# A change to a kernel

A Trainium2 kernel in Tile for eight cores. Each change is traced through the code before it is run; then its result is given, and at the end why.

## The inputs

From the reference program:

~~~python
kernel_name = 'mk_adj_resnorm_d2_adj_r2_4a912c'
~~~

The reference program's inputs, by name, type and shape, before any split over the cores:

~~~text
x: bfloat16 [5120, 64]
adj: bfloat16 [5120, 5120]
L0_gnn_W_u: bfloat16 [64, 64]
L0_gnn_diag_u: bfloat16 [2048]
L0_gnn_par_u: bfloat16 [2]
L0_gnn_W_i: bfloat16 [64, 64]
L0_gnn_diag_i: bfloat16 [3072]
L0_gnn_par_i: bfloat16 [2]
L0_gnn_ln_gamma: bfloat16 [64]
L0_gnn_ln_beta: bfloat16 [64]
L1_gnn_t: bfloat16 [1]
L1_gnn_B: bfloat16 [64, 64]
L1_gnn_W1: bfloat16 [65, 128]
L1_gnn_b1: bfloat16 [128]
L1_gnn_W2: bfloat16 [128, 64]
L1_gnn_b2: bfloat16 [64]
~~~

## The kernel

This version passes the check below.

~~~python
import concourse.bass as bass
import concourse.tile as tile
from concourse import mybir
from concourse.masks import make_identity
BF = mybir.dt.bfloat16
F32 = mybir.dt.float32
ALU = mybir.AluOpType
ACT = mybir.ActivationFunctionType
AX = mybir.AxisListType
N = 5120
D = 64
NC = 8
R = N // NC
P = 128
K = R // P
CB = R // P
T = N // P
NU = 2048
TU = NU // P
E1 = D + 1
PIECES = ((0,), (1, 2), (3, 4))
TAIL = ((0, 1, 2), (3, 4))
LEAD = 11
CHUNKS = (2, 3, 5, 5, 5, 5, 5, 5, 3, 2)
GATE = 3
def input_shard_spec():
    return {
        "adj": (None, ("core_a", "core_b", "hbm")),
        "x": (("core_a", "core_b", "hbm"), None),
    }
def kernel(tc, ins, outs):
    nc = tc.nc
    out = outs[0]
    x, adj = ins["x"], ins["adj"]
    groups = [list(range(NC))]
    with (
        tc.sbuf_pool(name="big", bufs=1) as big,
        tc.sbuf_pool(name="cst", bufs=1) as cst,
        tc.sbuf_pool(name="wk", bufs=1) as wk,
    ):
        nc.scalar.preload_act_table(ACT.Sqrt)
        xo = cst.tile([P, K, D], BF, name="xo")
        nc.sync.dma_start(out=xo[:], in_=x[:, :].rearrange("(k p) f -> p k f", p=P))
        w_sb = cst.tile([D, 2, D], BF, name="w_sb")
        dgr = cst.tile([T, P], BF, name="dgr")
        par = cst.tile([D, 2, 2], BF, name="par")
        nc.sync.dma_start(out=w_sb[:, 0, :], in_=ins["L0_gnn_W_u"][:, :])
        nc.sync.dma_start(out=w_sb[:, 1, :], in_=ins["L0_gnn_W_i"][:, :])
        nc.scalar.dma_start(out=dgr[0:TU, :], in_=ins["L0_gnn_diag_u"][:].rearrange("(t p) -> t p", p=P))
        nc.scalar.dma_start(out=dgr[TU:T, :], in_=ins["L0_gnn_diag_i"][:].rearrange("(t p) -> t p", p=P))
        nc.gpsimd.dma_start(out=par[:, 0, :], in_=ins["L0_gnn_par_u"][:].unsqueeze(0).broadcast_to([D, 2]))
        nc.gpsimd.dma_start(out=par[:, 1, :], in_=ins["L0_gnn_par_i"][:].unsqueeze(0).broadcast_to([D, 2]))
        a_sb = big.tile([P, T, R], BF, name="a_sb")
        a_view = adj[:, :].rearrange("(t p) c -> p t c", p=P)
        first = [sum(CHUNKS[:i]) for i in range(len(CHUNKS))]
        def load_a(i):
            nc.sync.dma_start(out=a_sb[:, first[i]:first[i] + CHUNKS[i], :], in_=a_view[:, first[i]:first[i] + CHUNKS[i], :])
        for i in range(GATE):
            load_a(i)
        ident = cst.tile([P, P], BF, name="ident")
        make_identity(nc, ident[:])
        eps = cst.tile([P, 1], F32, name="eps")
        nc.vector.memset(eps[:], 1e-5)
        pid_v = nc.vector.partition_id()
        pid_t = nc.tensor.partition_id()
        e_own = cst.tile([P, K, D], BF, name="e_own")
        e_sb = cst.tile([P, NC, K * D], BF, name="e_sb")
        at = big.tile([P, CB, T, P], BF, name="at")
        z_sb = cst.tile([P, CB, E1], BF, name="z_sb")
        nc.vector.memset(z_sb[:, :, D:E1], 1.0)
        bT = cst.tile([D, D], BF, name="bT")
        hb = cst.tile([P, 1], F32, name="hb")
        with (
            tc.psum_pool(name="pse", bufs=1) as pse,
            tc.psum_pool(name="psz", bufs=1) as psz,
            tc.psum_pool(name="pst", bufs=4) as pst,
        ):
            psx = pse.tile([P, 1024], BF, name="psx")
            xT = cst.tile([D, K, P], BF, name="xT")
            for k in range(K):
                nc.tensor.transpose(psx[0:D, k * P:(k + 1) * P], xo[:, k, :], ident[:])
            nc.scalar.copy(xT[:].rearrange("f k p -> f (k p)"), psx[0:D, 0:R])
            nc.tensor.transpose(psx[:, R:R + T], dgr[:, :], ident[0:T, 0:T])
            ws = cst.tile([D, 2], F32, name="ws")
            nc.vector.tensor_reduce(ws[:], w_sb[:], axis=AX.X, op=ALU.add)
            wm = cst.tile([D, 2, D], F32, name="wm")
            nc.vector.scalar_tensor_tensor(wm[:], ws[:].unsqueeze(2).broadcast_to([D, 2, D]), -1.0 / D, w_sb[:],
                                           op0=ALU.mult, op1=ALU.add)
            cpar = cst.tile([D, 2], F32, name="cpar")
            nc.vector.tensor_tensor(cpar[:], par[:, :, 0], par[:, :, 1], op=ALU.mult)
            w3 = cst.tile([D, 4 * D], BF, name="w3")
            for j, s in enumerate((0, 1, 1, 1)):
                nc.vector.tensor_scalar(w3[:, j * D:(j + 1) * D], wm[:, s, :], cpar[:, s:s + 1], None, op0=ALU.mult)
            pw = pse.tile([P, 512], F32, name="pw")
            for k in range(K):
                side = (pid_t * K + k) >> 4
                nc.tensor.matmul(pw[:, k * D:(k + 1) * D], lhsT=xT[:, k, :], rhs=w3[:, bass.ds(side * D, D)],
                                 start=True, stop=True)
            xs = cst.tile([P, K], F32, name="xs")
            nc.vector.tensor_reduce(xs[:], xo[:], axis=AX.X, op=ALU.add)
            xc = cst.tile([P, K, D], F32, name="xc")
            nc.vector.scalar_tensor_tensor(xc[:], xs[:].unsqueeze(2).broadcast_to([P, K, D]), -1.0 / D, xo[:],
                                           op0=ALU.mult, op1=ALU.add)
            dgc = cst.tile([P, K], F32, name="dgc")
            nc.vector.tensor_copy(dgc[:], psx[:, R:R + T][:, bass.ds(pid_v * K, K)])
            for k in range(K):
                nc.vector.scalar_tensor_tensor(e_own[:, k, :], pw[:, k * D:(k + 1) * D], dgc[:, k:k + 1], xc[:, k, :],
                                               op0=ALU.mult, op1=ALU.add)
            nc.vector.tensor_copy(a_sb[:, first[GATE], 0:1], e_own[:, K - 1, 0:1])
            with tc.collective(replica_groups=groups, shared_outs=[e_sb[:]], sems=1) as cc:
                (recv,) = cc.sems
                inc = cc.remote_dma_broadcast_einops(e_sb[:], e_own[:].rearrange("p k f -> p (k f)"), remote_sem=recv,
                                                     repeat="R p f -> S p R f")
                cc.wait_inc(recv, inc, acquire=[e_sb[:]])
            for i in range(GATE, len(CHUNKS)):
                load_a(i)
            vecs = cst.tile([P, 3, D], BF, name="vecs")
            for j, nm in enumerate(("L0_gnn_ln_gamma", "L0_gnn_ln_beta", "L1_gnn_b2")):
                nc.sync.dma_start(out=vecs[:, j, :], in_=ins[nm][:].unsqueeze(0).broadcast_to([P, D]))
            b_sb = cst.tile([D, D], BF, name="b_sb")
            nc.sync.dma_start(out=b_sb[:], in_=ins["L1_gnn_B"][:, :])
            w1 = cst.tile([D, P], BF, name="w1")
            nc.sync.dma_start(out=w1[:], in_=ins["L1_gnn_W1"][0:D, :])
            w1b = cst.tile([2, P], BF, name="w1b")
            nc.sync.dma_start(out=w1b[0:1, :], in_=ins["L1_gnn_W1"][D:D + 1, :])
            nc.sync.dma_start(out=w1b[1:2, :], in_=ins["L1_gnn_b1"][:].unsqueeze(0))
            tb = cst.tile([2, 1], BF, name="tb")
            nc.vector.memset(tb[:], 1.0)
            nc.sync.dma_start(out=tb[0:1, :], in_=ins["L1_gnn_t"][:].unsqueeze(0))
            w2 = cst.tile([P, D], BF, name="w2")
            nc.sync.dma_start(out=w2[:], in_=ins["L1_gnn_W2"][:, :])
            zp = psz.tile([P, CB, D], F32, name="zp")
            def transpose_tile(t):
                pt = pst.tile([P, CB, P], BF, name="pt")
                for c in range(CB):
                    nc.tensor.transpose(pt[:, c, :], a_sb[:, t, c * P:(c + 1) * P], ident[:])
                if t % 5 < 3:
                    nc.vector.tensor_copy(at[:, :, t, :], pt[:])
                else:
                    nc.scalar.copy(at[:, :, t, :], pt[:])
            def z_tile(t):
                for c in range(CB):
                    nc.tensor.matmul(zp[:, c, :], lhsT=a_sb[:, t, c * P:(c + 1) * P],
                                     rhs=e_sb[:, t // K, (t % K) * D:(t % K + 1) * D],
                                     start=(t == 0 and c == 0), stop=(t == T - 1), skip_group_check=True)
            done = 0
            for t in range(T):
                transpose_tile(t)
                while done < t + 1 and done < 2 * (t - LEAD):
                    z_tile(done)
                    done += 1
            while done < T:
                z_tile(done)
                done += 1
            nc.vector.tensor_copy(z_sb[:, 0:2, 0:D], zp[:, 0:2, :])
            nc.scalar.copy(z_sb[:, 2:CB, 0:D], zp[:, 2:CB, :])
            nc.tensor.transpose(psx[0:D, 0:D], b_sb[:], ident[0:D, 0:D])
            nc.vector.tensor_copy(bT[:], psx[0:D, 0:D])
            nc.tensor.matmul(pw[:, 0:1], lhsT=w1b[:], rhs=tb[:], start=True, stop=True)
            nc.vector.tensor_copy(hb[:], pw[:, 0:1])
        def bc(v, n):
            return v.unsqueeze(1).broadcast_to([P, n, D])
        res2 = wk.tile([P, K, D], F32, name="res2")
        nc.vector.scalar_tensor_tensor(res2[:], xo[:], 2.0, bc(vecs[:, 1, :], K), op0=ALU.mult, op1=ALU.add)
        hp = [wk.tile([P, NC, len(ks) * E1], BF, name=f"hp{i}") for i, ks in enumerate(PIECES)]
        hr = [wk.tile([P, NC, len(ks) * E1], BF, name=f"hr{i}") for i, ks in enumerate(PIECES)]
        gp = [wk.tile([P, NC, len(ks) * D], BF, name=f"gp{i}") for i, ks in enumerate(TAIL)]
        gr = [wk.tile([P, NC, len(ks) * D], BF, name=f"gr{i}") for i, ks in enumerate(TAIL)]
        fin = [wk.tile([P, NC, len(ks) * D], BF, name=f"fin{i}") for i, ks in enumerate(TAIL)]
        x1 = wk.tile([P, K, D], BF, name="x1")
        x1T = wk.tile([D, K, P], BF, name="x1T")
        xb = wk.tile([P, K, D], BF, name="xb")
        deg = wk.tile([P, K], F32, name="deg")
        y = wk.tile([P, K, D], F32, name="y")
        st = wk.tile([P, K, 6], F32, name="st")
        mv = wk.tile([P, 3, K, 2], F32, name="mv")
        sd = wk.tile([P, 3, K], F32, name="sd")
        rs = wk.tile([P, 3, K], F32, name="rs")
        sq = wk.tile([P, K, D], F32, name="sq")
        hg = wk.tile([P, K, D], F32, name="hg")
        base = wk.tile([P, K, D], BF, name="base")
        x1p = wk.tile([P, K, D], F32, name="x1p")
        hT = wk.tile([P, K, P], BF, name="hT")
        x2 = wk.tile([P, K, D], BF, name="x2")
        def rstd(j, lo, hi, var, scale):
            nc.scalar.activation(sd[:, j, lo:hi], var, ACT.Sqrt, bias=eps[:], scale=scale)
            nc.vector.reciprocal(rs[:, j, lo:hi], sd[:, j, lo:hi])
        def stats(j, k, src):
            nc.vector.bn_stats(out=st[:, k, :], in_=src)
            nc.vector.bn_aggr(out=mv[:, j, k, :], in_=st[:, k, :])
        with tc.psum_pool(name="msc", bufs=3) as msc:
            with tc.psum_pool(name="psh", bufs=4) as psh, \
                    tc.collective(replica_groups=groups, shared_outs=[h[:] for h in hr], sems=len(PIECES)) as cc:
                incs = []
                flip = True
                for i, ks in enumerate(PIECES):
                    n = len(ks)
                    step = min(512 // (n * E1), NC // 2)
                    for d0 in range(0, NC, step):
                        d1 = min(d0 + step, NC)
                        ph = psh.tile([P, 512], F32, name="ph")
                        for d in range(d0, d1):
                            for j, k in enumerate(ks):
                                o = ((d - d0) * n + j) * E1
                                for c in range(CB):
                                    nc.tensor.matmul(ph[:, o:o + E1], lhsT=at[:, c, d * K + k, :], rhs=z_sb[:, c, :],
                                                     start=(c == 0), stop=(c == CB - 1))
                        dst = hp[i][:, d0:d1, :].rearrange("p d f -> p (d f)")
                        if flip:
                            nc.vector.tensor_copy(dst, ph[:, 0:(d1 - d0) * n * E1])
                        else:
                            nc.scalar.copy(dst, ph[:, 0:(d1 - d0) * n * E1])
                        flip = not flip
                    incs.append(cc.remote_dma_broadcast_einops(hr[i][:], hp[i][:], remote_sem=cc.sems[i],
                                                               rearrange="R P S F -> S P R F"))
                for i in range(len(PIECES)):
                    cc.wait_inc(cc.sems[i], incs[i], acquire=[hr[i][:]])
            def hsum(i):
                n = len(PIECES[i])
                m = msc.tile([P, 512], F32, name="m")
                for r in range(NC):
                    nc.tensor.matmul(m[:, 0:n * E1], lhsT=ident[:], rhs=hr[i][:, r, :], start=(r == 0), stop=(r == NC - 1))
                return m[:, 0:n * E1].rearrange("p (k f) -> p k f", f=E1)
            def norms(i, hs):
                ks = PIECES[i]
                lo, hi = ks[0], ks[-1] + 1
                for j, k in enumerate(ks):
                    nc.scalar.activation(sq[:, k, :], hs[:, j, 0:D], ACT.Square, accum_out=mv[:, 0, k, 0:1])
                nc.vector.tensor_tensor(hg[:, lo:hi, :], hs[:, :, 0:D], bc(vecs[:, 0, :], hi - lo), op=ALU.mult)
                nc.vector.tensor_scalar(deg[:, lo:hi], hs[:, :, D], -1.0, None, op0=ALU.mult)
                rstd(0, lo, hi, mv[:, 0, lo:hi, 0], 1.0 / D)
                for k in ks:
                    nc.vector.scalar_tensor_tensor(y[:, k, :], hg[:, k, :], rs[:, 0, k:k + 1], res2[:, k, :],
                                                   op0=ALU.mult, op1=ALU.add)
                for k in ks:
                    stats(1, k, y[:, k, :])
                rstd(1, lo, hi, mv[:, 1, lo:hi, 1], 1.0)
                for k in ks:
                    nc.vector.tensor_scalar(x1[:, k, :], y[:, k, :], mv[:, 1, k, 0:1], rs[:, 1, k:k + 1],
                                            op0=ALU.subtract, op1=ALU.mult)
                nc.gpsimd.tensor_tensor(x1p[:, lo:hi, :], x1[:, lo:hi, :], bc(vecs[:, 2, :], hi - lo), op=ALU.add)
            def project(i):
                ks = PIECES[i]
                n, lo, hi = len(ks), ks[0], ks[-1] + 1
                m = msc.tile([P, 512], F32, name="m")
                pT = m[0:D, 256:256 + n * P // 2].bitcast(BF)
                for j, k in enumerate(ks):
                    nc.tensor.transpose(pT[:, j * P:(j + 1) * P], x1[:, k, :], ident[:])
                nc.vector.tensor_copy(x1T[:, lo:hi, :].rearrange("f k p -> f (k p)"), pT)
                for j, k in enumerate(ks):
                    nc.tensor.matmul(m[:, j * D:(j + 1) * D], lhsT=x1T[:, k, :], rhs=bT[:], start=True, stop=True)
                nc.scalar.copy(xb[:, lo:hi, :].rearrange("p k f -> p (k f)"), m[:, 0:n * D])
                for j, k in enumerate(ks):
                    nc.vector.scalar_tensor_tensor(x1p[:, k, :], m[:, j * D:(j + 1) * D], deg[:, k:k + 1], x1p[:, k, :],
                                                   op0=ALU.mult, op1=ALU.add)
            with tc.psum_pool(name="psg", bufs=1) as psg:
                acc = [psg.tile([P, NC, D], F32, name=f"acc{k}") for k in range(K)]
                def spread(k, cs):
                    for c in cs:
                        for d in range(NC):
                            nc.tensor.matmul(acc[k][:, d, :], lhsT=at[:, c, d * K + k, :], rhs=xb[:, c, :],
                                             start=(c == 0 and d == 0), stop=(c == CB - 1), skip_group_check=True)
                for i, ks in enumerate(PIECES):
                    norms(i, hsum(i))
                    project(i)
                    if i < len(PIECES) - 1:
                        for c in ks:
                            for k in range(K):
                                spread(k, (c,))
                with tc.collective(replica_groups=groups, shared_outs=[g[:] for g in gr], sems=2) as cc:
                    incs = []
                    for i, ks in enumerate(TAIL):
                        for j, k in enumerate(ks):
                            spread(k, PIECES[-1])
                            dst = gp[i][:].rearrange("p d (k f) -> p d k f", f=D)[:, :, j, :]
                            h = NC // 2
                            nc.vector.tensor_copy(dst[:, 0:h], acc[k][:, 0:h, :])
                            nc.scalar.copy(dst[:, h:], acc[k][:, h:, :])
                        incs.append(cc.remote_dma_broadcast_einops(gr[i][:], gp[i][:], remote_sem=cc.sems[i],
                                                                   rearrange="R P S F -> S P R F"))
                    for i in range(2):
                        cc.wait_inc(cc.sems[i], incs[i], acquire=[gr[i][:]])
                for lo, hi in ((0, 3), (3, 5)):
                    m = msc.tile([P, 512], F32, name="m")
                    w = (hi - lo) * P
                    nc.tensor.matmul(m[:, 0:w], lhsT=w1[:], rhs=x1T[:, lo:hi, :].rearrange("f k p -> f (k p)"),
                                     start=True, stop=True)
                    nc.scalar.activation(hT[:, lo:hi, :].rearrange("h k p -> h (k p)"), m[:, 0:w], ACT.Tanh, bias=hb[:])
                nc.scalar.preload_act_table(ACT.Sqrt)
                m = msc.tile([P, 512], F32, name="m")
                for k in range(K):
                    nc.tensor.matmul(m[:, k * D:(k + 1) * D], lhsT=hT[:, k, :], rhs=w2[:], start=True, stop=True)
                nc.vector.tensor_tensor(base[:].rearrange("p k f -> p (k f)"), m[:, 0:K * D],
                                        x1p[:].rearrange("p k f -> p (k f)"), op=ALU.add)
                with tc.collective(replica_groups=groups, shared_outs=[f[:] for f in fin], sems=2) as cc:
                    incs = []
                    for i, ks in enumerate(TAIL):
                        n, lo, hi = len(ks), ks[0], ks[-1] + 1
                        m = msc.tile([P, 512], F32, name="m")
                        nc.tensor.matmul(m[:, 0:n * D], lhsT=ident[:], rhs=base[:, lo:hi, :].rearrange("p k f -> p (k f)"),
                                         start=True, stop=False)
                        for r in range(NC):
                            nc.tensor.matmul(m[:, 0:n * D], lhsT=ident[:], rhs=gr[i][:, r, :],
                                             start=False, stop=(r == NC - 1))
                        for j, k in enumerate(ks):
                            stats(2, k, m[:, j * D:(j + 1) * D])
                        rstd(2, lo, hi, mv[:, 2, lo:hi, 1], 1.0)
                        for j, k in enumerate(ks):
                            nc.vector.tensor_scalar(x2[:, k, :], m[:, j * D:(j + 1) * D], mv[:, 2, k, 0:1],
                                                    rs[:, 2, k:k + 1], op0=ALU.subtract, op1=ALU.mult)
                        incs.append(cc.remote_dma_broadcast_einops(
                            fin[i][:], x2[:, lo:hi, :].rearrange("p k f -> p (k f)"), remote_sem=cc.sems[i],
                            repeat="R p f -> S p R f"))
                    for i in range(2):
                        cc.wait_inc(cc.sems[i], incs[i], acquire=[fin[i][:]])
        o_view = out[:, :].rearrange("(d k p) f -> p d k f", d=NC, p=P)
        for i, ks in enumerate(TAIL):
            for j, k in enumerate(ks):
                eng = nc.sync if k % 2 == 0 else nc.scalar
                eng.dma_start(out=o_view[:, :, k, :], in_=fin[i][:].rearrange("p d (k f) -> p d k f", f=D)[:, :, j, :])
~~~

## The check

Each version is built for the chip and then run in the instruction-level simulator with its race detector on. The run must end, and the outputs must be finite and agree with the reference within bounds. A version can fail by a data race, a semaphore race, a deadlock, NaN or inf, wrong values, a read of memory that it has not written, or a refusal by the build. The simulator fills memory that was never written with NaN and refuses most reads of bytes that still belong to an earlier tile. Tile gives a tile its slot at its first write; tiles of one tag take their slots in the order in which the code first writes them, while other ready work may be reordered; a deadlock over slots is found when the kernel is built.

## Change 1, to the kernel above

~~~diff
--- before.py
+++ after.py
@@ -18,11 +18,11 @@
 NU = 2048
 TU = NU // P
 E1 = D + 1
-PIECES = ((0,), (1, 2), (3, 4))
+HALF = NC // 2
 TAIL = ((0, 1, 2), (3, 4))
+CHUNKS = (2, 2, 3, 3, 3, 5, 5, 5, 5, 4, 2, 1)
+GATE = 5
 LEAD = 11
-CHUNKS = (2, 3, 5, 5, 5, 5, 5, 5, 3, 2)
-GATE = 3
 def input_shard_spec():
     return {
         "adj": (None, ("core_a", "core_b", "hbm")),
@@ -33,36 +33,37 @@
     out = outs[0]
     x, adj = ins["x"], ins["adj"]
     groups = [list(range(NC))]
+    q = tc.keep_in_program_order
     with (
         tc.sbuf_pool(name="big", bufs=1) as big,
         tc.sbuf_pool(name="cst", bufs=1) as cst,
         tc.sbuf_pool(name="wk", bufs=1) as wk,
     ):
-        nc.scalar.preload_act_table(ACT.Sqrt)
+        pid_t = nc.tensor.partition_id()
+        pid_v = nc.vector.partition_id()
+        ident = cst.tile([P, P], BF, name="ident")
+        make_identity(nc, ident[:])
         xo = cst.tile([P, K, D], BF, name="xo")
-        nc.sync.dma_start(out=xo[:], in_=x[:, :].rearrange("(k p) f -> p k f", p=P))
         w_sb = cst.tile([D, 2, D], BF, name="w_sb")
         dgr = cst.tile([T, P], BF, name="dgr")
         par = cst.tile([D, 2, 2], BF, name="par")
-        nc.sync.dma_start(out=w_sb[:, 0, :], in_=ins["L0_gnn_W_u"][:, :])
-        nc.sync.dma_start(out=w_sb[:, 1, :], in_=ins["L0_gnn_W_i"][:, :])
-        nc.scalar.dma_start(out=dgr[0:TU, :], in_=ins["L0_gnn_diag_u"][:].rearrange("(t p) -> t p", p=P))
-        nc.scalar.dma_start(out=dgr[TU:T, :], in_=ins["L0_gnn_diag_i"][:].rearrange("(t p) -> t p", p=P))
-        nc.gpsimd.dma_start(out=par[:, 0, :], in_=ins["L0_gnn_par_u"][:].unsqueeze(0).broadcast_to([D, 2]))
-        nc.gpsimd.dma_start(out=par[:, 1, :], in_=ins["L0_gnn_par_i"][:].unsqueeze(0).broadcast_to([D, 2]))
         a_sb = big.tile([P, T, R], BF, name="a_sb")
         a_view = adj[:, :].rearrange("(t p) c -> p t c", p=P)
         first = [sum(CHUNKS[:i]) for i in range(len(CHUNKS))]
         def load_a(i):
-            nc.sync.dma_start(out=a_sb[:, first[i]:first[i] + CHUNKS[i], :], in_=a_view[:, first[i]:first[i] + CHUNKS[i], :])
+            q(nc.sync.dma_start(out=a_sb[:, first[i]:first[i] + CHUNKS[i], :],
+                                in_=a_view[:, first[i]:first[i] + CHUNKS[i], :]))
+        nc.sync.dma_start(out=xo[:], in_=x[:, :].rearrange("(k p) f -> p k f", p=P))
         for i in range(GATE):
             load_a(i)
-        ident = cst.tile([P, P], BF, name="ident")
-        make_identity(nc, ident[:])
+        q(nc.scalar.dma_start(out=w_sb[:, 0, :], in_=ins["L0_gnn_W_u"][:, :]))
+        q(nc.scalar.dma_start(out=w_sb[:, 1, :], in_=ins["L0_gnn_W_i"][:, :]))
+        q(nc.scalar.dma_start(out=par[:, 0, :], in_=ins["L0_gnn_par_u"][:].unsqueeze(0).broadcast_to([D, 2])))
+        q(nc.gpsimd.dma_start(out=par[:, 1, :], in_=ins["L0_gnn_par_i"][:].unsqueeze(0).broadcast_to([D, 2])))
+        q(nc.gpsimd.dma_start(out=dgr[0:TU, :], in_=ins["L0_gnn_diag_u"][:].rearrange("(t p) -> t p", p=P)))
+        q(nc.gpsimd.dma_start(out=dgr[TU:T, :], in_=ins["L0_gnn_diag_i"][:].rearrange("(t p) -> t p", p=P)))
         eps = cst.tile([P, 1], F32, name="eps")
         nc.vector.memset(eps[:], 1e-5)
-        pid_v = nc.vector.partition_id()
-        pid_t = nc.tensor.partition_id()
         e_own = cst.tile([P, K, D], BF, name="e_own")
         e_sb = cst.tile([P, NC, K * D], BF, name="e_sb")
         at = big.tile([P, CB, T, P], BF, name="at")
@@ -70,43 +71,69 @@
         nc.vector.memset(z_sb[:, :, D:E1], 1.0)
         bT = cst.tile([D, D], BF, name="bT")
         hb = cst.tile([P, 1], F32, name="hb")
+        vecs = cst.tile([P, 3, D], BF, name="vecs")
+        b_sb = cst.tile([D, D], BF, name="b_sb")
+        w1 = cst.tile([D, P], BF, name="w1")
+        w1b = cst.tile([2, P], BF, name="w1b")
+        tb = cst.tile([2, 1], BF, name="tb")
+        w2 = cst.tile([P, D], BF, name="w2")
+        nc.vector.memset(tb[:], 1.0)
         with (
             tc.psum_pool(name="pse", bufs=1) as pse,
             tc.psum_pool(name="psz", bufs=1) as psz,
             tc.psum_pool(name="pst", bufs=4) as pst,
         ):
+            zp = psz.tile([P, CB, D], F32, name="zp")
+            def transpose_tile(t, vector):
+                pt = pst.tile([P, CB, P], BF, name="pt")
+                for c in range(CB):
+                    q(nc.tensor.transpose(pt[:, c, :], a_sb[:, t, c * P:(c + 1) * P], ident[:]))
+                if vector:
+                    q(nc.vector.tensor_copy(at[:, :, t, :], pt[:]))
+                else:
+                    q(nc.scalar.copy(at[:, :, t, :], pt[:]))
+            def z_tile(t):
+                for c in range(CB):
+                    q(nc.tensor.matmul(zp[:, c, :], lhsT=a_sb[:, t, c * P:(c + 1) * P],
+                                       rhs=e_sb[:, t // K, (t % K) * D:(t % K + 1) * D],
+                                       start=(t == 0 and c == 0), stop=(t == T - 1), skip_group_check=True))
             psx = pse.tile([P, 1024], BF, name="psx")
             xT = cst.tile([D, K, P], BF, name="xT")
             for k in range(K):
-                nc.tensor.transpose(psx[0:D, k * P:(k + 1) * P], xo[:, k, :], ident[:])
-            nc.scalar.copy(xT[:].rearrange("f k p -> f (k p)"), psx[0:D, 0:R])
-            nc.tensor.transpose(psx[:, R:R + T], dgr[:, :], ident[0:T, 0:T])
+                q(nc.tensor.transpose(psx[0:D, k * P:(k + 1) * P], xo[:, k, :], ident[:]))
+            q(nc.vector.tensor_copy(xT[:].rearrange("f k p -> f (k p)"), psx[0:D, 0:R]))
+            xs = cst.tile([P, K], F32, name="xs")
+            q(nc.vector.tensor_reduce(xs[:], xo[:], axis=AX.X, op=ALU.add))
+            xc = cst.tile([P, K, D], F32, name="xc")
+            q(nc.vector.scalar_tensor_tensor(xc[:], xs[:].unsqueeze(2).broadcast_to([P, K, D]), -1.0 / D, xo[:],
+                                             op0=ALU.mult, op1=ALU.add))
+            transpose_tile(0, False)
+            transpose_tile(1, False)
             ws = cst.tile([D, 2], F32, name="ws")
-            nc.vector.tensor_reduce(ws[:], w_sb[:], axis=AX.X, op=ALU.add)
+            q(nc.vector.tensor_reduce(ws[:], w_sb[:], axis=AX.X, op=ALU.add))
             wm = cst.tile([D, 2, D], F32, name="wm")
-            nc.vector.scalar_tensor_tensor(wm[:], ws[:].unsqueeze(2).broadcast_to([D, 2, D]), -1.0 / D, w_sb[:],
-                                           op0=ALU.mult, op1=ALU.add)
+            q(nc.vector.scalar_tensor_tensor(wm[:], ws[:].unsqueeze(2).broadcast_to([D, 2, D]), -1.0 / D, w_sb[:],
+                                             op0=ALU.mult, op1=ALU.add))
             cpar = cst.tile([D, 2], F32, name="cpar")
-            nc.vector.tensor_tensor(cpar[:], par[:, :, 0], par[:, :, 1], op=ALU.mult)
+            q(nc.vector.tensor_tensor(cpar[:], par[:, :, 0], par[:, :, 1], op=ALU.mult))
             w3 = cst.tile([D, 4 * D], BF, name="w3")
-            for j, s in enumerate((0, 1, 1, 1)):
-                nc.vector.tensor_scalar(w3[:, j * D:(j + 1) * D], wm[:, s, :], cpar[:, s:s + 1], None, op0=ALU.mult)
+            q(nc.vector.tensor_scalar(w3[:, 0:D], wm[:, 0, :], cpar[:, 0:1], None, op0=ALU.mult))
+            q(nc.vector.tensor_scalar(w3[:, D:].rearrange("f (j g) -> f j g", g=D),
+                                      wm[:, 1:2, :].broadcast_to([D, 3, D]), cpar[:, 1:2], None, op0=ALU.mult))
+            psd = pse.tile([P, T], BF, name="psd")
+            q(nc.tensor.transpose(psd[:], dgr[:, :], ident[0:T, 0:T]))
             pw = pse.tile([P, 512], F32, name="pw")
             for k in range(K):
                 side = (pid_t * K + k) >> 4
-                nc.tensor.matmul(pw[:, k * D:(k + 1) * D], lhsT=xT[:, k, :], rhs=w3[:, bass.ds(side * D, D)],
-                                 start=True, stop=True)
-            xs = cst.tile([P, K], F32, name="xs")
-            nc.vector.tensor_reduce(xs[:], xo[:], axis=AX.X, op=ALU.add)
-            xc = cst.tile([P, K, D], F32, name="xc")
-            nc.vector.scalar_tensor_tensor(xc[:], xs[:].unsqueeze(2).broadcast_to([P, K, D]), -1.0 / D, xo[:],
-                                           op0=ALU.mult, op1=ALU.add)
+                q(nc.tensor.matmul(pw[:, k * D:(k + 1) * D], lhsT=xT[:, k, :], rhs=w3[:, bass.ds(side * D, D)],
+                                   start=True, stop=True))
             dgc = cst.tile([P, K], F32, name="dgc")
-            nc.vector.tensor_copy(dgc[:], psx[:, R:R + T][:, bass.ds(pid_v * K, K)])
+            q(nc.vector.tensor_copy(dgc[:], psd[:, bass.ds(pid_v * K, K)]))
             for k in range(K):
-                nc.vector.scalar_tensor_tensor(e_own[:, k, :], pw[:, k * D:(k + 1) * D], dgc[:, k:k + 1], xc[:, k, :],
-                                               op0=ALU.mult, op1=ALU.add)
-            nc.vector.tensor_copy(a_sb[:, first[GATE], 0:1], e_own[:, K - 1, 0:1])
+                q(nc.vector.scalar_tensor_tensor(e_own[:, k, :], pw[:, k * D:(k + 1) * D], dgc[:, k:k + 1], xc[:, k, :],
+                                                 op0=ALU.mult, op1=ALU.add))
+            g0 = first[GATE]
+            q(nc.vector.tensor_copy(a_sb[:, g0:T, 0], e_own[:, K - 1, 0:T - g0]))
             with tc.collective(replica_groups=groups, shared_outs=[e_sb[:]], sems=1) as cc:
                 (recv,) = cc.sems
                 inc = cc.remote_dma_broadcast_einops(e_sb[:], e_own[:].rearrange("p k f -> p (k f)"), remote_sem=recv,
@@ -114,200 +141,211 @@
                 cc.wait_inc(recv, inc, acquire=[e_sb[:]])
             for i in range(GATE, len(CHUNKS)):
                 load_a(i)
-            vecs = cst.tile([P, 3, D], BF, name="vecs")
+            q(nc.sync.dma_start(out=b_sb[:], in_=ins["L1_gnn_B"][:, :]))
             for j, nm in enumerate(("L0_gnn_ln_gamma", "L0_gnn_ln_beta", "L1_gnn_b2")):
-                nc.sync.dma_start(out=vecs[:, j, :], in_=ins[nm][:].unsqueeze(0).broadcast_to([P, D]))
-            b_sb = cst.tile([D, D], BF, name="b_sb")
-            nc.sync.dma_start(out=b_sb[:], in_=ins["L1_gnn_B"][:, :])
-            w1 = cst.tile([D, P], BF, name="w1")
-            nc.sync.dma_start(out=w1[:], in_=ins["L1_gnn_W1"][0:D, :])
-            w1b = cst.tile([2, P], BF, name="w1b")
-            nc.sync.dma_start(out=w1b[0:1, :], in_=ins["L1_gnn_W1"][D:D + 1, :])
-            nc.sync.dma_start(out=w1b[1:2, :], in_=ins["L1_gnn_b1"][:].unsqueeze(0))
-            tb = cst.tile([2, 1], BF, name="tb")
-            nc.vector.memset(tb[:], 1.0)
-            nc.sync.dma_start(out=tb[0:1, :], in_=ins["L1_gnn_t"][:].unsqueeze(0))
-            w2 = cst.tile([P, D], BF, name="w2")
-            nc.sync.dma_start(out=w2[:], in_=ins["L1_gnn_W2"][:, :])
-            zp = psz.tile([P, CB, D], F32, name="zp")
-            def transpose_tile(t):
-                pt = pst.tile([P, CB, P], BF, name="pt")
-                for c in range(CB):
-                    nc.tensor.transpose(pt[:, c, :], a_sb[:, t, c * P:(c + 1) * P], ident[:])
-                if t % 5 < 3:
-                    nc.vector.tensor_copy(at[:, :, t, :], pt[:])
-                else:
-                    nc.scalar.copy(at[:, :, t, :], pt[:])
-            def z_tile(t):
-                for c in range(CB):
-                    nc.tensor.matmul(zp[:, c, :], lhsT=a_sb[:, t, c * P:(c + 1) * P],
-                                     rhs=e_sb[:, t // K, (t % K) * D:(t % K + 1) * D],
-                                     start=(t == 0 and c == 0), stop=(t == T - 1), skip_group_check=True)
+                q(nc.sync.dma_start(out=vecs[:, j, :], in_=ins[nm][:].unsqueeze(0).broadcast_to([P, D])))
+            q(nc.sync.dma_start(out=w1[:], in_=ins["L1_gnn_W1"][0:D, :]))
+            q(nc.sync.dma_start(out=w2[:], in_=ins["L1_gnn_W2"][:, :]))
+            q(nc.sync.dma_start(out=w1b[0:1, :], in_=ins["L1_gnn_W1"][D:D + 1, :]))
+            q(nc.sync.dma_start(out=w1b[1:2, :], in_=ins["L1_gnn_b1"][:].unsqueeze(0)))
+            q(nc.sync.dma_start(out=tb[0:1, :], in_=ins["L1_gnn_t"][:].unsqueeze(0)))
             done = 0
-            for t in range(T):
-                transpose_tile(t)
+            for t in range(2, T):
+                transpose_tile(t, t % 5 < 3)
                 while done < t + 1 and done < 2 * (t - LEAD):
                     z_tile(done)
                     done += 1
             while done < T:
                 z_tile(done)
                 done += 1
-            nc.vector.tensor_copy(z_sb[:, 0:2, 0:D], zp[:, 0:2, :])
-            nc.scalar.copy(z_sb[:, 2:CB, 0:D], zp[:, 2:CB, :])
-            nc.tensor.transpose(psx[0:D, 0:D], b_sb[:], ident[0:D, 0:D])
-            nc.vector.tensor_copy(bT[:], psx[0:D, 0:D])
-            nc.tensor.matmul(pw[:, 0:1], lhsT=w1b[:], rhs=tb[:], start=True, stop=True)
-            nc.vector.tensor_copy(hb[:], pw[:, 0:1])
-        def bc(v, n):
-            return v.unsqueeze(1).broadcast_to([P, n, D])
-        res2 = wk.tile([P, K, D], F32, name="res2")
-        nc.vector.scalar_tensor_tensor(res2[:], xo[:], 2.0, bc(vecs[:, 1, :], K), op0=ALU.mult, op1=ALU.add)
-        hp = [wk.tile([P, NC, len(ks) * E1], BF, name=f"hp{i}") for i, ks in enumerate(PIECES)]
-        hr = [wk.tile([P, NC, len(ks) * E1], BF, name=f"hr{i}") for i, ks in enumerate(PIECES)]
+            q(nc.scalar.copy(z_sb[:, 0:2, 0:D], zp[:, 0:2, :]))
+            q(nc.vector.tensor_copy(z_sb[:, 2:CB, 0:D], zp[:, 2:CB, :]))
+        hp = [wk.tile([P, NC, E1], BF, name=f"hp{k}") for k in range(K)]
+        hr = [wk.tile([P, NC, E1], BF, name=f"hr{k}") for k in range(K)]
         gp = [wk.tile([P, NC, len(ks) * D], BF, name=f"gp{i}") for i, ks in enumerate(TAIL)]
         gr = [wk.tile([P, NC, len(ks) * D], BF, name=f"gr{i}") for i, ks in enumerate(TAIL)]
         fin = [wk.tile([P, NC, len(ks) * D], BF, name=f"fin{i}") for i, ks in enumerate(TAIL)]
+        res2 = wk.tile([P, K, D], F32, name="res2")
+        gam = wk.tile([P, E1], F32, name="gam")
         x1 = wk.tile([P, K, D], BF, name="x1")
         x1T = wk.tile([D, K, P], BF, name="x1T")
         xb = wk.tile([P, K, D], BF, name="xb")
-        deg = wk.tile([P, K], F32, name="deg")
+        hg = wk.tile([P, K, E1], F32, name="hg")
         y = wk.tile([P, K, D], F32, name="y")
         st = wk.tile([P, K, 6], F32, name="st")
         mv = wk.tile([P, 3, K, 2], F32, name="mv")
         sd = wk.tile([P, 3, K], F32, name="sd")
         rs = wk.tile([P, 3, K], F32, name="rs")
         sq = wk.tile([P, K, D], F32, name="sq")
-        hg = wk.tile([P, K, D], F32, name="hg")
         base = wk.tile([P, K, D], BF, name="base")
         x1p = wk.tile([P, K, D], F32, name="x1p")
+        dx = wk.tile([P, K, D], F32, name="dx")
         hT = wk.tile([P, K, P], BF, name="hT")
         x2 = wk.tile([P, K, D], BF, name="x2")
-        def rstd(j, lo, hi, var, scale):
-            nc.scalar.activation(sd[:, j, lo:hi], var, ACT.Sqrt, bias=eps[:], scale=scale)
-            nc.vector.reciprocal(rs[:, j, lo:hi], sd[:, j, lo:hi])
-        def stats(j, k, src):
-            nc.vector.bn_stats(out=st[:, k, :], in_=src)
-            nc.vector.bn_aggr(out=mv[:, j, k, :], in_=st[:, k, :])
+        def bc(v, n):
+            return v.unsqueeze(1).broadcast_to([P, n, D])
+        q(nc.gpsimd.memset(gam[:, D:E1], 1.0))
+        q(nc.gpsimd.tensor_copy(gam[:, 0:D], vecs[:, 0, :]))
+        q(nc.gpsimd.tensor_tensor(res2[:], xo[:], bc(vecs[:, 1, :], K), op=ALU.add))
+        q(nc.gpsimd.tensor_tensor(res2[:], res2[:], xo[:], op=ALU.add))
         with tc.psum_pool(name="msc", bufs=3) as msc:
-            with tc.psum_pool(name="psh", bufs=4) as psh, \
-                    tc.collective(replica_groups=groups, shared_outs=[h[:] for h in hr], sems=len(PIECES)) as cc:
-                incs = []
-                flip = True
-                for i, ks in enumerate(PIECES):
-                    n = len(ks)
-                    step = min(512 // (n * E1), NC // 2)
-                    for d0 in range(0, NC, step):
-                        d1 = min(d0 + step, NC)
-                        ph = psh.tile([P, 512], F32, name="ph")
-                        for d in range(d0, d1):
-                            for j, k in enumerate(ks):
-                                o = ((d - d0) * n + j) * E1
-                                for c in range(CB):
-                                    nc.tensor.matmul(ph[:, o:o + E1], lhsT=at[:, c, d * K + k, :], rhs=z_sb[:, c, :],
-                                                     start=(c == 0), stop=(c == CB - 1))
-                        dst = hp[i][:, d0:d1, :].rearrange("p d f -> p (d f)")
-                        if flip:
-                            nc.vector.tensor_copy(dst, ph[:, 0:(d1 - d0) * n * E1])
-                        else:
-                            nc.scalar.copy(dst, ph[:, 0:(d1 - d0) * n * E1])
-                        flip = not flip
-                    incs.append(cc.remote_dma_broadcast_einops(hr[i][:], hp[i][:], remote_sem=cc.sems[i],
-                                                               rearrange="R P S F -> S P R F"))
-                for i in range(len(PIECES)):
-                    cc.wait_inc(cc.sems[i], incs[i], acquire=[hr[i][:]])
-            def hsum(i):
-                n = len(PIECES[i])
-                m = msc.tile([P, 512], F32, name="m")
+            m = msc.tile([P, 512], F32, name="m")
+            mb = m[0:D, 0:D // 2].bitcast(BF)
+            q(nc.tensor.transpose(mb, b_sb[:], ident[0:D, 0:D]))
+            q(nc.vector.tensor_copy(bT[:], mb))
+            m = msc.tile([P, 512], F32, name="m")
+            q(nc.tensor.matmul(m[:, 0:1], lhsT=w1b[:], rhs=tb[:], start=True, stop=True))
+            q(nc.vector.tensor_copy(hb[:], m[:, 0:1]))
+            items = []
+            def add(time, fn, *args):
+                items.append((time, len(items), fn, args))
+            ph, hs, xm = {}, {}, {}
+            def h_part(k, half):
+                t = ph[k, half] = psh.tile([P, 512], F32, name="ph")
+                for d in range(HALF):
+                    for c in range(CB):
+                        q(nc.tensor.matmul(t[:, d * E1:(d + 1) * E1], lhsT=at[:, c, (half * HALF + d) * K + k, :],
+                                           rhs=z_sb[:, c, :], start=(c == 0), stop=(c == CB - 1)))
+            def h_out(k, half):
+                dst = hp[k][:, half * HALF:(half + 1) * HALF, :].rearrange("p d f -> p (d f)")
+                if half == 0:
+                    q(nc.vector.tensor_copy(dst, ph[k, half][:, 0:HALF * E1]))
+                else:
+                    q(nc.scalar.copy(dst, ph[k, half][:, 0:HALF * E1]))
+            def h_send(k):
+                inc = cc.remote_dma_broadcast_einops(hr[k][:], hp[k][:], remote_sem=cc.sems[k],
+                                                     rearrange="R P S F -> S P R F")
+                cc.wait_inc(cc.sems[k], inc, acquire=[hr[k][:]])
+            def h_sum(k):
+                t = hs[k] = msc.tile([P, 512], F32, name="m")
                 for r in range(NC):
-                    nc.tensor.matmul(m[:, 0:n * E1], lhsT=ident[:], rhs=hr[i][:, r, :], start=(r == 0), stop=(r == NC - 1))
-                return m[:, 0:n * E1].rearrange("p (k f) -> p k f", f=E1)
-            def norms(i, hs):
-                ks = PIECES[i]
-                lo, hi = ks[0], ks[-1] + 1
-                for j, k in enumerate(ks):
-                    nc.scalar.activation(sq[:, k, :], hs[:, j, 0:D], ACT.Square, accum_out=mv[:, 0, k, 0:1])
-                nc.vector.tensor_tensor(hg[:, lo:hi, :], hs[:, :, 0:D], bc(vecs[:, 0, :], hi - lo), op=ALU.mult)
-                nc.vector.tensor_scalar(deg[:, lo:hi], hs[:, :, D], -1.0, None, op0=ALU.mult)
-                rstd(0, lo, hi, mv[:, 0, lo:hi, 0], 1.0 / D)
-                for k in ks:
-                    nc.vector.scalar_tensor_tensor(y[:, k, :], hg[:, k, :], rs[:, 0, k:k + 1], res2[:, k, :],
-                                                   op0=ALU.mult, op1=ALU.add)
-                for k in ks:
-                    stats(1, k, y[:, k, :])
-                rstd(1, lo, hi, mv[:, 1, lo:hi, 1], 1.0)
-                for k in ks:
-                    nc.vector.tensor_scalar(x1[:, k, :], y[:, k, :], mv[:, 1, k, 0:1], rs[:, 1, k:k + 1],
-                                            op0=ALU.subtract, op1=ALU.mult)
-                nc.gpsimd.tensor_tensor(x1p[:, lo:hi, :], x1[:, lo:hi, :], bc(vecs[:, 2, :], hi - lo), op=ALU.add)
-            def project(i):
-                ks = PIECES[i]
-                n, lo, hi = len(ks), ks[0], ks[-1] + 1
-                m = msc.tile([P, 512], F32, name="m")
-                pT = m[0:D, 256:256 + n * P // 2].bitcast(BF)
-                for j, k in enumerate(ks):
-                    nc.tensor.transpose(pT[:, j * P:(j + 1) * P], x1[:, k, :], ident[:])
-                nc.vector.tensor_copy(x1T[:, lo:hi, :].rearrange("f k p -> f (k p)"), pT)
-                for j, k in enumerate(ks):
-                    nc.tensor.matmul(m[:, j * D:(j + 1) * D], lhsT=x1T[:, k, :], rhs=bT[:], start=True, stop=True)
-                nc.scalar.copy(xb[:, lo:hi, :].rearrange("p k f -> p (k f)"), m[:, 0:n * D])
-                for j, k in enumerate(ks):
-                    nc.vector.scalar_tensor_tensor(x1p[:, k, :], m[:, j * D:(j + 1) * D], deg[:, k:k + 1], x1p[:, k, :],
-                                                   op0=ALU.mult, op1=ALU.add)
+                    q(nc.tensor.matmul(t[:, 0:E1], lhsT=ident[:], rhs=hr[k][:, r, :], start=(r == 0), stop=(r == NC - 1)))
+            def square(k):
+                q(nc.scalar.activation(sq[:, k, :], hs[k][:, 0:D], ACT.Square, accum_out=mv[:, 0, k, 0:1]))
+            def times_gamma(k):
+                q(nc.vector.tensor_tensor(hg[:, k, :], hs[k][:, 0:E1], gam[:], op=ALU.mult))
+            def root(j, lo, hi, var, scale):
+                q(nc.scalar.activation(sd[:, j, lo:hi], var, ACT.Sqrt, bias=eps[:], scale=scale))
+            def recip(j, lo, hi):
+                q(nc.vector.reciprocal(rs[:, j, lo:hi], sd[:, j, lo:hi]))
+            def residual(k):
+                q(nc.vector.scalar_tensor_tensor(y[:, k, :], hg[:, k, 0:D], rs[:, 0, k:k + 1], res2[:, k, :],
+                                                 op0=ALU.mult, op1=ALU.add))
+            def bn(k, src):
+                q(nc.vector.bn_stats(out=st[:, k, :], in_=src))
+            def bn2(j, k):
+                q(nc.vector.bn_aggr(out=mv[:, j, k, :], in_=st[:, k, :]))
+            def norm2(k):
+                q(nc.vector.tensor_scalar(x1[:, k, :], y[:, k, :], mv[:, 1, k, 0:1], rs[:, 1, k:k + 1],
+                                          op0=ALU.subtract, op1=ALU.mult))
+            def flip(k):
+                t = xm[k] = msc.tile([P, 512], F32, name="m")
+                q(nc.tensor.transpose(t[0:D, 256:256 + P // 2].bitcast(BF), x1[:, k, :], ident[:]))
+            def flip_out(k):
+                q(nc.vector.tensor_copy(x1T[:, k, :], xm[k][0:D, 256:256 + P // 2].bitcast(BF)))
+            def proj(k):
+                q(nc.tensor.matmul(xm[k][:, 0:D], lhsT=x1T[:, k, :], rhs=bT[:], start=True, stop=True))
+            def proj_out(k):
+                if k < 3:
+                    q(nc.scalar.copy(xb[:, k, :], xm[k][:, 0:D]))
+                else:
+                    q(nc.vector.tensor_copy(xb[:, k, :], xm[k][:, 0:D]))
+            s0 = (3.3, 4.9, 6.5, 7.7, 9.4)
+            f0 = (6.55, 8.5, 10.2, 11.6, 13.0)
+            m0 = (7.46, 9.3, 10.75, 12.1, 13.6)
+            for k in range(K):
+                b = 1.32 * k
+                add(b, h_part, k, 0)
+                add(b + .75, h_out, k, 0)
+                add(b + .67, h_part, k, 1)
+                add(b + 1.42, h_out, k, 1)
+                add(b + 1.43, h_send, k)
+                s = s0[k]
+                add(s, h_sum, k)
+                add(s + .45, square, k)
+                add(s + .50, times_gamma, k)
+                add(s + .78, root, 0, k, k + 1, mv[:, 0, k, 0:1], 1.0 / D)
+                add(s + 1.1, recip, 0, k, k + 1)
+                add(s + 1.3, residual, k)
+                add(s + 1.62, bn, k, y[:, k, :])
+                add(s + 1.88, bn2, 1, k)
+                add(s + 2.1, root, 1, k, k + 1, mv[:, 1, k, 1:2], 1.0)
+                add(s + 2.42, recip, 1, k, k + 1)
+                add(s + 2.62, norm2, k)
+                add(f0[k], flip, k)
+                add(f0[k] + .3, flip_out, k)
+                add(m0[k], proj, k)
+                add(m0[k] + .3, proj_out, k)
+            def run(lo, hi):
+                for time, _, fn, args in sorted(items):
+                    if lo <= time < hi:
+                        fn(*args)
+            with tc.collective(replica_groups=groups, shared_outs=[h[:] for h in hr], sems=K) as cc:
+                with tc.psum_pool(name="psh", bufs=4) as psh:
+                    run(-1, 6.9)
             with tc.psum_pool(name="psg", bufs=1) as psg:
                 acc = [psg.tile([P, NC, D], F32, name=f"acc{k}") for k in range(K)]
-                def spread(k, cs):
-                    for c in cs:
+                def spread(c, ks):
+                    for k in ks:
                         for d in range(NC):
-                            nc.tensor.matmul(acc[k][:, d, :], lhsT=at[:, c, d * K + k, :], rhs=xb[:, c, :],
-                                             start=(c == 0 and d == 0), stop=(c == CB - 1), skip_group_check=True)
-                for i, ks in enumerate(PIECES):
-                    norms(i, hsum(i))
-                    project(i)
-                    if i < len(PIECES) - 1:
-                        for c in ks:
-                            for k in range(K):
-                                spread(k, (c,))
+                            q(nc.tensor.matmul(acc[k][:, d, :], lhsT=at[:, c, d * K + k, :], rhs=xb[:, c, :],
+                                               start=(c == 0 and d == 0), stop=(c == CB - 1), skip_group_check=True))
+                hid = {}
+                def hidden(lo, hi):
+                    t = hid[lo] = msc.tile([P, 512], F32, name="m")
+                    q(nc.tensor.matmul(t[:, 0:(hi - lo) * P], lhsT=w1[:], rhs=x1T[:, lo:hi, :].rearrange("f k p -> f (k p)"),
+                                       start=True, stop=True))
+                def hidden_out(lo, hi):
+                    q(nc.scalar.activation(hT[:, lo:hi, :].rearrange("h k p -> h (k p)"), hid[lo][:, 0:(hi - lo) * P],
+                                           ACT.Tanh, bias=hb[:]))
+                for c in range(CB - 1):
+                    add(f0[c + 1] - .5, spread, c, (0, 1))
+                    add(f0[c + 1] + .1, spread, c, (2, 3, 4))
+                add(13.05, hidden, 0, 3)
+                add(13.3, hidden_out, 0, 3)
+                add(13.9, hidden, 3, 5)
+                add(14.2, hidden_out, 3, 5)
+                run(6.9, 99)
+                q(nc.gpsimd.tensor_tensor(x1p[:], x1[:], bc(vecs[:, 2, :], K), op=ALU.add))
                 with tc.collective(replica_groups=groups, shared_outs=[g[:] for g in gr], sems=2) as cc:
                     incs = []
                     for i, ks in enumerate(TAIL):
                         for j, k in enumerate(ks):
-                            spread(k, PIECES[-1])
+                            spread(CB - 1, (k,))
                             dst = gp[i][:].rearrange("p d (k f) -> p d k f", f=D)[:, :, j, :]
-                            h = NC // 2
-                            nc.vector.tensor_copy(dst[:, 0:h], acc[k][:, 0:h, :])
-                            nc.scalar.copy(dst[:, h:], acc[k][:, h:, :])
+                            q(nc.vector.tensor_copy(dst[:, 0:HALF], acc[k][:, 0:HALF, :]))
+                            q(nc.scalar.copy(dst[:, HALF:], acc[k][:, HALF:, :]))
                         incs.append(cc.remote_dma_broadcast_einops(gr[i][:], gp[i][:], remote_sem=cc.sems[i],
                                                                    rearrange="R P S F -> S P R F"))
                     for i in range(2):
                         cc.wait_inc(cc.sems[i], incs[i], acquire=[gr[i][:]])
-                for lo, hi in ((0, 3), (3, 5)):
-                    m = msc.tile([P, 512], F32, name="m")
-                    w = (hi - lo) * P
-                    nc.tensor.matmul(m[:, 0:w], lhsT=w1[:], rhs=x1T[:, lo:hi, :].rearrange("f k p -> f (k p)"),
-                                     start=True, stop=True)
-                    nc.scalar.activation(hT[:, lo:hi, :].rearrange("h k p -> h (k p)"), m[:, 0:w], ACT.Tanh, bias=hb[:])
-                nc.scalar.preload_act_table(ACT.Sqrt)
+                q(nc.scalar.preload_act_table(ACT.Sqrt))
+                q(nc.vector.tensor_tensor(dx[:], xb[:], hg[:, :, D:E1].broadcast_to([P, K, D]), op=ALU.mult))
+                q(nc.vector.tensor_tensor(x1p[:], x1p[:], dx[:], op=ALU.subtract))
                 m = msc.tile([P, 512], F32, name="m")
                 for k in range(K):
-                    nc.tensor.matmul(m[:, k * D:(k + 1) * D], lhsT=hT[:, k, :], rhs=w2[:], start=True, stop=True)
-                nc.vector.tensor_tensor(base[:].rearrange("p k f -> p (k f)"), m[:, 0:K * D],
-                                        x1p[:].rearrange("p k f -> p (k f)"), op=ALU.add)
+                    q(nc.tensor.matmul(m[:, k * D:(k + 1) * D], lhsT=hT[:, k, :], rhs=w2[:], start=True, stop=True))
+                q(nc.vector.tensor_tensor(base[:].rearrange("p k f -> p (k f)"), m[:, 0:K * D],
+                                          x1p[:].rearrange("p k f -> p (k f)"), op=ALU.add))
                 with tc.collective(replica_groups=groups, shared_outs=[f[:] for f in fin], sems=2) as cc:
                     incs = []
                     for i, ks in enumerate(TAIL):
                         n, lo, hi = len(ks), ks[0], ks[-1] + 1
                         m = msc.tile([P, 512], F32, name="m")
-                        nc.tensor.matmul(m[:, 0:n * D], lhsT=ident[:], rhs=base[:, lo:hi, :].rearrange("p k f -> p (k f)"),
-                                         start=True, stop=False)
+                        q(nc.tensor.matmul(m[:, 0:n * D], lhsT=ident[:], rhs=base[:, lo:hi, :].rearrange("p k f -> p (k f)"),
+                                           start=True, stop=False))
                         for r in range(NC):
-                            nc.tensor.matmul(m[:, 0:n * D], lhsT=ident[:], rhs=gr[i][:, r, :],
-                                             start=False, stop=(r == NC - 1))
+                            q(nc.tensor.matmul(m[:, 0:n * D], lhsT=ident[:], rhs=gr[i][:, r, :],
+                                               start=False, stop=(r == NC - 1)))
                         for j, k in enumerate(ks):
-                            stats(2, k, m[:, j * D:(j + 1) * D])
-                        rstd(2, lo, hi, mv[:, 2, lo:hi, 1], 1.0)
+                            bn(k, m[:, j * D:(j + 1) * D])
+                        for k in ks:
+                            bn2(2, k)
+                        root(2, lo, hi, mv[:, 2, lo:hi, 1], 1.0)
+                        recip(2, lo, hi)
                         for j, k in enumerate(ks):
-                            nc.vector.tensor_scalar(x2[:, k, :], m[:, j * D:(j + 1) * D], mv[:, 2, k, 0:1],
-                                                    rs[:, 2, k:k + 1], op0=ALU.subtract, op1=ALU.mult)
+                            q(nc.vector.tensor_scalar(x2[:, k, :], m[:, j * D:(j + 1) * D], mv[:, 2, k, 0:1],
+                                                      rs[:, 2, k:k + 1], op0=ALU.subtract, op1=ALU.mult))
                         incs.append(cc.remote_dma_broadcast_einops(
                             fin[i][:], x2[:, lo:hi, :].rearrange("p k f -> p (k f)"), remote_sem=cc.sems[i],
                             repeat="R p f -> S p R f"))
~~~

### Trace

1. Hunks in order.
- Constants: `PIECES` goes; `HALF`=4, twelve `CHUNKS`, `GATE`=5.
- Head: `q = tc.keep_in_program_order`; first Sqrt preload removed; small loads move from sync to scalar/gpsimd; `ident` and partition ids move up.
- Phase one: new PSUM tile `psd`; `zp` and helpers move up; tiles 0 and 1 are transposed early; the `w3` loop becomes two instructions; the gate copy covers `a_sb[:, g0:T, 0]`.
- Late loads reordered; `bT` and `hb` move to `msc`; `res2` and `gam` on gpsimd.
- Middle: a timed list of `items`, one exchange per k (5 sems), tags "ph" and "m".
- Tail: `hidden` moves earlier; `x1p` is formed from `dx`; statistics split into `bn`, `bn2`, `root`, `recip`.

2. Chunks. 2+2+3+3+3+5+5+5+5+4+2+1 = 40 = T. `first[5]` = 13. The gate copy writes [P, 27] from `e_own[:, K - 1, 0:27]`, and 27 ≤ 64. Each gated chunk (13, 18, 23, 28, 33, 37, 39) contains a touched column, so its load is a tracked write after that copy and overwrites the dummy. Chunk 0 covers tiles 0 and 1, so the early transposes read loaded bytes. Tiles 2 to 39 follow all loads in code order. No stale value survives.

3. Could the gate close a cycle? The copy needs `e_own`, which needs `pw`, `xc`, `dgc`. These need `xo` (sync, traced before gated loads), `w_sb` and `par` (scalar, gpsimd) and `dgr` (gpsimd). None sits behind a gated load. PE runs transposes 0 and 1, then `psd`, then `pw`; the scalar copies for tiles 0 and 1 need only PE. The chain is acyclic.

4. PSUM, phase one: `psx` 2048 B, `psd` 80 B padded to a bank, `pw` 2048 B, `zp` 1280 B, four `pt` of 1280 B. That is 3+1+4 = 8 banks, exactly the 8 the Trainium skill gives. Later: `msc` 3 + `psh` 4 = 7, then 3 + five `acc` of 8*64*4 = 2048 B = 8. All fit, and the pools are nested so that `psh` closes before `psg` opens.

5. `psd` takes `dgr` [40,128] with `ident[0:T, 0:T]`, giving [128,40]. The read at `pid_v * K` runs from 0 to 35, plus 5 = 40, in bounds. It starts at multiples of 10 bytes; the Trainium skill's PSUM page allows reads at any multiple of the element size. `wm[:, 1:2, :]` broadcast to [D,3,D] matches `w3[:, D:]` of 192 columns.

6. Phase-one accumulation: `z_tile` sets start only at t=0, c=0. With `q` on every matmul the order is that of the code. At t=12 the loop runs z tiles 0 and 1, at t=13 tiles 2 and 3. `done < t + 1` prevents running ahead. `zp` is read by scalar and vector in one bank; Tile serializes a same-bank pair within a tensor.

7. Does the sort fail or misorder? Entries carry a unique `len(items)`, so functions are never compared. `run(-1, 6.9)` takes the last send at 5.28+1.43 = 6.71. No `h_part` or `h_out` is left over for after `psh` closes (last out 6.70). Spreads begin at 8.0, after `acc` exists. `cc` in `h_send` is the five-sem collective, as all five sends run there.

8. Sends versus sums: sends 1.43, 2.75, 4.07, 5.39, 6.71; sums 3.3, 4.9, 6.5, 7.7, 9.4. Every `hr[k]` is acquired before its reading is traced. Send and wait now alternate per k: a core's wait k follows its own send k, and send k reads `hp[k]`, which comes from `at` and `z_sb`, not from a remote sum. PE order could matter: `h_sum(0)` at 3.3 stands before `h_part(3, 0)` at 3.96, yet it needs only sends 0 of all cores, each of which issues it earlier. No cross-core cycle. Each k has its own semaphore, so increments cannot mix.

9. Per-k chain, k=0: sum 3.3, square 3.75, gamma 3.8, root 4.08, recip 4.4, residual 4.6, bn 4.92, bn2 5.18, root 5.4, recip 5.72, norm2 5.92, flip 6.55, flip_out 6.85, proj 7.46, proj_out 7.76. For k=4: norm2 12.02, flip 13.0, flip_out 13.3, proj 13.6, proj_out 13.9. For k=2: norm2 9.12, flip 10.2, flip_out 10.5, proj 10.75, proj_out 11.05. Spreads: c=0 at 8.0 after 7.76; c=1 at 9.7 after 9.6; c=2 at 11.1 after 11.05; c=3 at 12.5 after 12.4. The margins are small but every writer is traced before its reader.

10. Slots of "m", three, in first-write order: `mb`, hb, sum0 3.3, sum1 4.9, sum2 6.5, flip0 6.55, sum3 7.7, flip1 8.5, sum4 9.4, flip2 10.2, flip3 11.6, flip4 13.0, hidden0 13.05, hidden3 13.9, MLP, two tails. It is enough that the tile three back, and those before it, have finished: flip0 after sum0 (3.8); sum3 after sum1 (5.4); flip1 after sum2 (7.0); sum4 after flip0 (7.76); flip2 after sum3 (8.2); flip3 after flip1 (9.6); flip4 after sum4 (9.9); hidden0 after flip2 (11.05); hidden3 after flip3 (12.4); MLP after flip4 (13.9). All precede in program order, so no slot deadlock. "ph" has four slots: part(1,0) at 1.32 follows out(0,0) at 0.75, and at most two are live.

11. `acc[k]`: c=0, d=0 starts the bank and d=1..7 overwrite on clear bits. c=1..3 follow, and c=4 is in the tail with `xb[:, 4]`. `h_part` groups are sequential, with columns to 4*65 = 260. In flip tiles, the transposed bytes sit in columns 256–319; `proj` clears bits, not data, and waits for `x1T`, hence for the read.

12. Values. `gam[:, D]`=1 keeps `hg[:, k, D]` equal to the degree; `dx` = xb·deg and `x1p - dx` matches the old `-deg` form, with bf16 `xb` instead of f32 PSUM. The spread already uses that rounded `xb`, so the error stays of bf16 size. `res2` = xo+beta+xo. `gam` and `res2` are read after their gpsimd writers. `hidden` at 13.9 reads `x1T[:, 4]` of 13.3, and `hb` is set before the list.

13. Engine legality: gpsimd operands are all SBUF; `times_gamma` has one PSUM input; `dx` has two SBUF inputs from partition 0. Table loads: the Trainium skill says a pass inserts a load before each activation that needs one, so the removed preload costs only time. What `keep_in_program_order` does inside is not printed.

14. Weighing: no fault found. The riskiest new access is `h_sum` reading `hr[k]` inside the still open collective; `cc.wait_inc(cc.sems[k], inc, acquire=[hr[k][:]])` closes it. The remainder is the unseen behaviour of `q` and the collective. The forecast is a pass.

Verdict before the run: it passes the check (chance of passing: 77 in 100).

### Result

The version passed the check.

## Why change 1 passed

A near version read memory that it had not written, or went out of bounds:

~~~text
concourse.bass_interp.WorkerFailure: Worker process crashed during simulation: 1 (exit code 1), 2 (exit code 1), 3 (exit code 1), 4 (exit code 1), 5 (exit code 1), 6 (exit code 1), 7 (exit code 1), 8 (exit code 1)
Worker 1 raised RuntimeError: Attempt to read data for sbuf tensor xb_718 (id: 53) accessed memory that's uninitialized
(The other workers' errors are in this exception's `raised`, and on stderr.)
~~~

From that version to this one:

~~~diff
--- before.py
+++ after.py
@@ -253,5 +253,5 @@
             s0 = (3.3, 4.9, 6.5, 7.7, 9.4)
             f0 = (6.55, 8.5, 10.2, 11.6, 13.0)
-            m0 = (7.46, 9.3, 11.0, 12.4, 13.8)
+            m0 = (7.46, 9.3, 10.75, 12.1, 13.6)
             for k in range(K):
                 b = 1.32 * k
~~~

The easiest place to break was the hand-written times that order the list. `run` sorts `items` and calls them in that order, and this traced order is the only thing that puts the write of `xb[:, c, :]` before `spread` reads it. The rule from code and message together: a read traced before the first write gets no dependency on that write and meets unwritten memory.

`spread` for column c is first traced at `f0[c + 1] - .5`, that is 8.0, 9.7, 11.1 and 12.5 for c = 0 to 3. `proj_out` is traced at `m0[k] + .3`. With `m0 = (7.46, 9.3, 10.75, 12.1, 13.6)` this gives 7.76, 9.6, 11.05 and 12.4, so each writer precedes its reader, by only 0.05 for column 2. Column 4 at 13.9 precedes the tail's `spread(CB - 1, (k,))`.

The near version has `m0` 11.0 and 12.4 for columns 2 and 3, so their `proj_out` falls at 11.3 and 12.7, after the reads at 11.1 and 12.5. Its message names `xb_718` as uninitialized, which fits. It gives no column, but column 2 is likely the first met. The new `m0` also keeps `proj` after `flip_out`: 10.75 after 10.5, 12.1 after 11.9, 13.6 after 13.3.

On a chip. No chip run of this version is shown, and a pass in the simulator leaves that open.

The trace in hindsight. No step that bears on the verdict is false. Step 1 is loose on the small loads: only the two `w_sb` loads leave sync, the `dgr` loads go from scalar to gpsimd, and `par[:, 0, :]` goes from gpsimd to scalar. Step 9 decided the case: it recounted each `spread` against its `proj_out`, finding 8.0 after 7.76, 9.7 after 9.6, 11.1 after 11.05 and 12.5 after 12.4. The near version breaks two of those four pairs. Step 14 named `h_sum` reading `hr[k]` as the riskiest access, while the near run failed on `xb`. The result settles in the simulator the doubts left open in steps 13 and 14 about `keep_in_program_order` and the open collective; its inside is still not printed. Step 8's reading also holds by the settled rule: `cc.wait_inc` executes nothing by default, and later accesses of `hr[k]` wait.

To carry over. When a change schedules instructions by sorted time stamps, compute the stamp of every producer and of its earliest consumer, since a consumer sorted ahead of the first write is traced as a read of unwritten memory.
